# A change to a kernel

A Trainium2 kernel in raw Bass. Each change is traced through the code before it is run; then its result is given, and at the end why.

## The inputs

The reference program's inputs, by name, type and shape:

~~~text
x: float32 [6250, 256]
src: int32 [100000]
dst: int32 [100000]
edge_weight1: float32 [100000, 1]
L0_gnn_mW1: float32 [513, 256]
L0_gnn_mb1: float32 [256]
L0_gnn_ln_g: float32 [256]
L0_gnn_ln_b: float32 [256]
L0_gnn_mW2: float32 [256, 256]
L0_gnn_mb2: float32 [256]
L0_gnn_uW1: float32 [512, 256]
L0_gnn_ub1: float32 [256]
L0_gnn_uW2: float32 [256, 256]
L0_gnn_ub2: float32 [256]
L0_ffn_router_w: float32 [8, 256]
L0_ffn_w1: float32 [8, 256, 256]
L0_ffn_b1: float32 [8, 256]
L0_ffn_w2: float32 [8, 256, 256]
L0_ffn_b2: float32 [8, 256]
~~~

## The kernel

This version passes the check below. Parts that the changes do not touch are left out, as marked.

~~~python
from contextlib import ExitStack
import numpy as np
import concourse.bass as bass
from concourse import mybir
from concourse.alu_op_type import AluOpType as ALU
f32, bf16, i32 = mybir.dt.float32, mybir.dt.bfloat16, mybir.dt.int32
i16 = mybir.dt.int16
ACT = mybir.ActivationFunctionType
AX = mybir.AxisListType
P = 128
N, D, E, X = 6250, 256, 100000, 8
KC = D // P
NB = 125
BK = N // NB
EC = E // NB
CQ = 4
CF = 2 * CQ
GC = 50
NG = EC // GC
SB = 10
NS = GC // SB
# ... lines 22 to 26 left out
G = ((E + NG * BK * (CQ - 1)) // CQ + BK * (CT - 1)) // CT
PAIRS = -(-G // 2)
TB = 4
# ... lines 30 to 43 left out
assert BK * NB == N and EC * NB == E and NG * GC == EC and NS * SB == GC
# ... lines 45 to 47 left out
CB = 2
NC = GC // CB
# ... lines 50 to 77 left out
    last = (n - 1) // unroll
# ... lines 79 to 93 left out
def wait(eng, sem, value):
    if isinstance(value, int) and value <= 0:
        return
    eng.wait_ge(sem, value)
# ... lines 98 to 101 left out
def gnn_moe_kernel(nc, x, src, dst, edge_w, mW1, mb1, ln_g, ln_b, mW2, mb2, uW1, ub1, uW2, ub2,
                   router_w, w1, b1, w2, b2, out):
    ctx = ExitStack()
    with ctx:
        def sb(name, shape, dt=f32):
            return ctx.enter_context(nc.sbuf_tensor(name, shape, dt))
        def sem(name):
            return ctx.enter_context(nc.semaphore(name))
        ctx.enter_context(nc.allow_non_contiguous_dma(reason="small vectors laid along partitions"))
        recd = nc.dram_tensor("edge_records", (CH + NG * SPARE, CF), f32).ap()
# ... lines 112 to 134 left out
        ps = ctx.enter_context(nc.psum_tensor("ps", [P, 8, 512], f32))
        at = [0]
        def cut(floats, shape=None, dt=f32, restart=False, **dims):
# ... lines 138 to 151 left out
        def chunks(dt=f32):
            return cut(NG * BX, "p (g b) -> p g b", dt=dt, g=NG)
        nchi = chunks(i32)
        at[0] = 0
        nch, lc, before, delta, step_of, lcp, fresh = [chunks() for _ in range(7)]
        sel = [chunks() for _ in range(2)]
        ring_end = RI * SB * (P + 2 * LO)
        nchi = cut(NG * BX, "p (g b) -> p g b", dt=i32, g=NG)
        dsum = cut(NG * KQ, "p (g k) -> p g k", g=NG)
        jj = cut(NG * KQ, "p (g k) -> p g k", g=NG)
# ... lines 162 to 164 left out
        hi1 = cut(RI * SB * P, "p (r c n) -> p r c n", r=RI, c=SB)
        lov = cut(RI * SB * 2 * LO, "p (r c n f) -> p r c n f", r=RI, c=SB, n=LO)
        assert at[0] == ring_end
        lo1 = cut(2 * SB * LO // 2, "p (r c n) -> p r c n", dt=bf16, r=2, c=SB)
        prod = cut(2 * GC // NS * BK, "p (r c b) -> p r c b", r=2, c=SB)
        val = cut(EC * 2, "p (c f) -> p c f", f=2)
        onesf = cut(P)
        onesh = cut(P // 2, dt=bf16)
        trib = cut(P // 2, dt=bf16)
        pick = cut(NC, dt=bf16)[:, 0:2 * NC - 1]
        ahead = cut(NC + 1, dt=bf16)[:, 0:NC]
        spare = cut(NG)
# ... lines 177 to 201 left out
        tt = cut(NG * BK // 2, "p (g b) -> p g b", dt=bf16, g=NG)
        home = cut(NG * KQ, "p (g k) -> p g k", dt=i32, g=NG)
        ohb = ablk[:, :, :, :].rearrange("p b k n -> p (b k n)")
        ohl = rec[:, :, :].rearrange("p g f -> p (g f)").bitcast(bf16)
        def one_hot(g):
            flat = ohb[:, g * GC * BK:(g + 1) * GC * BK] if g < NG - 1 else ohl[:, 0:GC * BK]
            return flat.rearrange("p (c b) -> p c b", c=GC)
        prods = prod.rearrange("p r c b -> p (r c b)")
# ... lines 210 to 224 left out
        passed_pool = sem("passed_pool")
        passed_dve = sem("passed_dve")
        passed_act = sem("passed_act")
        src_in = sem("src_in")
        edges_in = sem("edges_in")
        x_in = sem("x_in")
        w_in = sem("w_in")
        w2_in = sem("w2_in")
        consts = sem("consts")
        zeros_set = sem("zeros_set")
        zeros_out = sem("zeros_out")
        pads_set = sem("pads_set")
        rk = sem("vector_chain")
        tri_ready = sem("tri_ready")
        oh_ready = sem("block_one_hots")
        cnt_ps = sem("counts_summed")
        tt_ps = sem("column_counts")
        tt_ready = sem("column_counts_copied")
        lc_ready = sem("chunk_starts")
        blk_ready = sem("blk_ready")
        blk_out = sem("blk_out")
        blk_in = sem("blk_in")
# ... lines 247 to 252 stand in the diff
        stat_mean = sem("row_means")
        stat_sq = sem("row_spreads")
        scat = [sem(f"scattered{i}") for i in range(RG)]
        scat_done = sem("scat_done")
        recl_in = sem("records_in")
        rows_ready = sem("rows_ready")
        rows_out = sem("rows_out")
        cols_ready = sem("columns_ready")
        cols_tr = sem("columns_turned")
        rel_copied = sem("rel_copied")
        dst_copied = sem("dst_copied")
        var_ready = sem("var_ready")
        std_ready = sem("std_ready")
        wcol_ready = sem("wcol_ready")
        wcol_out = sem("wcol_out")
        wcol_in = sem("wcol_in")
        w2g_ready = sem("w2g_ready")
        w2m_ready = sem("w2m_ready")
        bias_set = sem("bias_set")
        bias_ready = sem("bias_parts")
        hn_coef = sem("hn_coefficients")
        hn_ready = sem("hn_ready")
        hn_tr = sem("hn_tr")
        hnT_ready = sem("hnT_ready")
        ab_ready = sem("ab_ready")
# ... lines 278 to 283 left out
        u_ps = sem("u_ps")
        u_copied = sem("u_copied")
        u_stored = [sem("u_stored0"), sem("u_stored1")]
        LATE = BK - NG * NS // 2
        MID = BK - 2
        uouts = [uout, prods[:, 0:KC * 2 * NB].rearrange("p (k u n) -> p k u n", k=KC, u=2)]
        def late(t):
            return t >= BK - LATE
# ... lines 292 to 301 left out
        with nc.Block() as block:
            @block.sync
            def _(sp):
# ... lines 305 to 343 left out
                for t in range(BK - LATE):
                    stores(t)
                sp.wait_ge(sorted_ps, EC // SB)
                sp.dma_start(W2raw.rearrange("p (k n) -> p k n", k=KC),
                             mW2.rearrange("(k p) n -> p k n", p=P)).then_inc(w2_in, 16)
                for t in range(BK - LATE, MID):
# ... lines 350 to 370 left out
            def _(pool):
# ... lines 372 to 376 left out
                nc.gpsimd.memset(onesh, 1.0).then_inc(consts, 1)
                nc.gpsimd.memset(pick, 0.0).then_inc(consts, 1)
                nc.gpsimd.memset(ahead, 0.0).then_inc(consts, 1)
                nc.gpsimd.memset(tt[0:65], 0.0).then_inc(consts, 1)
# ... lines 381 to 384 left out
                nc.gpsimd.iota(jj, pattern=[[0, NG], [P, KQ]], base=0, channel_multiplier=1,
                               allow_small_or_imprecise_dtypes=True).then_inc(consts, 1)
                nc.gpsimd.iota(spare, pattern=[[SPARE, NG]], base=CH, channel_multiplier=0,
# ... lines 388 to 395 left out
                def after(ins):
                    made[0] += 1
                    ins.then_inc(bias_set, 1)
                    pool.wait_ge(bias_set, made[0])
                pool.wait_ge(w_in, 16 * 8)
                o, h = slice(0, 1), slice(0, 65)
                after(nc.gpsimd.tensor_copy(wcp[o, 0], w1c[o]))
                after(nc.gpsimd.tensor_tensor(w1c[o], w1c[o], wcp[o, 0], ALU.subtract))
                after(nc.gpsimd.tensor_copy(wcp[o, 1], w1c[o]))
                after(nc.gpsimd.tensor_tensor(w1c[o], w1c[o], wcp[o, 1], ALU.subtract))
                nc.gpsimd.tensor_copy(wcp[o, 2], w1c[o]).then_inc(wcol_ready, 1)
                after(nc.gpsimd.memset(mbp[h], 0.0))
                for k in range(3):
                    row = slice(32 * k, 32 * k + 1)
                    after(nc.gpsimd.tensor_copy(part[h], mb1b[h]))
                    nc.gpsimd.tensor_copy(mbp[row], part[row]).then_inc(bias_ready, 1)
                    pool.wait_ge(bias_ready, k + 1)
                    if k < 2:
                        after(nc.gpsimd.tensor_tensor(mb1b[h], mb1b[h], part[h], ALU.subtract))
                pool.wait_ge(home_ready, 1)
                pool.wait_ge(zeros_out, 64)
                for g in range(NG):
# ... lines 418 to 423 stand in the diff
                for i in range(RG):
                    pool.wait_ge(scat[i], 16 * KQ * (NG // RG))
                for p in TPARTS:
                    nc.gpsimd.dma_start(recl[p], recd[0:CH, :].rearrange("(t r) f -> t (r f)", t=TP)[p]).then_inc(recl_in, 16)
                pool.sem_inc(scat_done, 1)
                nc.gpsimd.memset(tabrow[:, 0:PADT], 0).then_inc(pads_set, 1)
                nc.gpsimd.memset(tabdve[:, 0:PADD], 0).then_inc(pads_set, 1)
            @block.vector
            def _(dve):
                done = [0]
                def link(ins):
                    done[0] += 1
                    ins.then_inc(rk, 1)
                    dve.wait_ge(rk, done[0])
                v = nc.vector
                def block_one_hots(g):
                    cols = blkf[e, g * GC:(g + 1) * GC]
                    v.tensor_tensor(one_hot(g)[e], cols.unsqueeze(2).to_broadcast([NB, GC, BK]),
                                    iota_f[e, 0:BK].unsqueeze(1).to_broadcast([NB, GC, BK]),
                                    ALU.is_equal).then_inc(oh_ready, 1)
                dve.wait_ge(src_in, 16)
                link(v.tensor_copy(srcf[e], srci[e]))
                link(v.tensor_scalar(blkf[e], srcf[e], -float(NB // 2), 1.0 / NB, ALU.add, ALU.mult))
# ... lines 447 to 449 left out
                for g in range(NG - 1):
                    block_one_hots(g)
                dve.wait_ge(zeros_out, 64)
                block_one_hots(NG - 1)
                v.tensor_copy(ahead[0:NC, :], tri[0:NC, 0:NC]).then_inc(tri_ready, 1)
                v.tensor_copy(trib, tri).then_inc(tri_ready, 1)
                for p in (32, 64):
                    v.memset(ahead[p:p + 1, :], float(CQ)).then_inc(tri_ready, 1)
                dve.wait_ge(edges_in, 32)
                link(v.scalar_tensor_tensor(out=relf[e], in0=blkf[e], scalar=-float(NB), in1=srcf[e],
                                            op0=ALU.mult, op1=ALU.add))
                link(v.tensor_scalar(relf[e], relf[e], 1.0, float(1 << 13), ALU.add, ALU.mult))
# ... lines 462 to 466 left out
                link(v.tensor_scalar(nchi[:, :, 0:BK].rearrange("p (h g) b -> p h g b", h=2),
                                     ps[:, 0:2, 0:NG // 2 * BK].rearrange("p h (g b) -> p h g b", g=NG // 2),
# ... lines 469 to 473 left out
                link(v.tensor_tensor_scan(lc.rearrange("p g b -> p (g b)"), fresh.rearrange("p g b -> p (g b)"),
                                          nch.rearrange("p g b -> p (g b)"), 0.0, ALU.mult, ALU.add))
# ... lines 476 to 480 left out
                v.tensor_copy(tt[32:33], step_of[32:33, :, 0:BK]).then_inc(lc_ready, 1)
                v.tensor_tensor(tt[64:65], lc[64:65, :, 0:BK], step_of[64:65, :, 0:BK], ALU.subtract).then_inc(lc_ready, 1)
                dve.wait_ge(lc_ready, 2)
                link(v.memset(before[:, 0, :], 0.0))
                for g in range(1, NG):
                    link(v.tensor_tensor(before[:, g, :], before[:, g - 1, :], nch[:, g - 1, :], ALU.add))
                link(v.tensor_tensor(tot, before[:, NG - 1, 0:BK], nch[:, NG - 1, 0:BK], ALU.add))
                link(v.tensor_scalar(ntilei, tot, float(CT - 1), None, ALU.add))
                link(v.tensor_scalar(ntilei, ntilei, 5, None, ALU.arith_shift_right))
                link(v.tensor_copy(ntile, ntilei))
                link(v.tensor_tensor_scan(start, onesf[:, 0:BK], ntile, 0.0, ALU.mult, ALU.add))
                link(v.tensor_tensor(start, start, ntile, ALU.subtract))
                ge = cmp.rearrange("p (k b) -> p k b", k=TABP)
                link(v.tensor_tensor(ge, start.unsqueeze(1).to_broadcast([P, TABP, BK]),
                                     gidx.unsqueeze(2).to_broadcast([P, TABP, BK]), ALU.is_le))
                link(v.tensor_reduce(out=tblk, in_=ge, axis=AX.X, op=ALU.add))
                v.tensor_scalar(tblki[:, 0], tblk, -1.0, float(3 * D), ALU.add, ALU.mult).then_inc(blk_ready, 1)
                v.tensor_scalar(tblki[:, 1], tblk, -1.0, float(D), ALU.add, ALU.mult).then_inc(blk_ready, 1)
                link(v.tensor_tensor(delta, before, lc, ALU.subtract))
                link(v.tensor_scalar(start, start, float(CT), None, ALU.mult))
                link(v.tensor_tensor(delta[:, :, 0:BK], delta[:, :, 0:BK], start.unsqueeze(1).to_broadcast([P, NG, BK]), ALU.add))
                link(v.tensor_copy(delta[:, :, BK], spare))
                link(v.tensor_copy(step_of[:, :, 0], delta[:, :, 0]))
                link(v.tensor_tensor(step_of[:, :, 1:BX], delta[:, :, 1:BX], delta[:, :, 0:BK], ALU.subtract))
                link(v.tensor_scalar(lcp, lc, pidn[:, 0:1], None, ALU.subtract))
                for k in range(KQ):
                    link(v.scalar_tensor_tensor(out=sel[k % 2], in0=lcp, scalar=float(P * k), in1=step_of,
                                                op0=ALU.is_le, op1=ALU.mult))
                    link(v.tensor_reduce(out=dsum[:, :, k], in_=sel[k % 2], axis=AX.X, op=ALU.add))
                link(v.tensor_tensor(home, dsum, jj, ALU.add))
                dve.sem_inc(home_ready, 1)
# ... lines 512 to 527 stand in the diff
                    link(v.tensor_scalar(ti[e], qi[e], 9, 2, ALU.arith_shift_right, ALU.logical_shift_left))
                    link(v.tensor_scalar(loi[e], qi[e], CQ - 1, None, ALU.bitwise_and))
                def split_b():
                    link(v.tensor_copy(hif[e], hii[e]))
                    link(v.tensor_tensor(lof[e], loi[e], ti[e], ALU.add))
                def operands(g, s):
                    m = g * NS + s
                    r = m % RI
                    wait(dve, sorted_ps, m - RI + 1)
                    wait(dve, lov_ready, m - 1)
                    cols = slice(s * SB, (s + 1) * SB)
                    v.tensor_tensor(lo1[e, m % 2], lof[e, cols].unsqueeze(2).to_broadcast([NB, SB, LO]),
                                    iota_f[e, 0:LO].unsqueeze(1).to_broadcast([NB, SB, LO]), ALU.is_equal).then_inc(rk, 1)
                    done[0] += 1
                    one = done[0]
                    v.tensor_tensor(hi1[e, r], hif[e, cols].unsqueeze(2).to_broadcast([NB, SB, P]),
                                    iota_f[e, :].unsqueeze(1).to_broadcast([NB, SB, P]), ALU.is_equal).then_inc(rk, 1)
                    done[0] += 1
                    dve.wait_ge(rk, one)
                    v.tensor_tensor(lov[e, r], lo1[e, m % 2].unsqueeze(3).to_broadcast([NB, SB, LO, 2]),
                                    val[e, g * GC + s * SB:g * GC + (s + 1) * SB, :].unsqueeze(2).to_broadcast([NB, SB, LO, 2]),
                                    ALU.mult).then_inc(lov_ready, 1)
                def second(t):
                    dve.wait_ge(b_copied, 2 * (t + 1))
                    wait(dve, c3_ready, t)
                    v.tensor_tensor(atmp[e], ps[e, ab_bank(t), 0:D], ablk[e, t, 0], ALU.subtract).then_inc(a_taken, 1)
                def third(t):
                    dve.wait_ge(c2_ready, t + 1)
                    v.tensor_tensor(ablk[e, t, 2], atmp[e], ablk[e, t, 1], ALU.subtract).then_inc(c3_ready, 1)
                def node_parts(m):
                    if m % 2 == 1 and m >= 3:
                        second((m - 3) // 2)
                    if m % 2 == 0 and m >= 4:
                        third((m - 4) // 2)
                dve.wait_ge(bias_ready, 3)
                dve.wait_ge(stat_sq, BK)
# ... lines 564 to 590 stand in the diff
                dve.wait_ge(w2_in, 16)
                for k in range(KC):
                    v.tensor_scalar(W2g[:, k], W2raw[:, k * D:(k + 1) * D], lng[:, k:k + 1], None,
                                    ALU.mult).then_inc(w2g_ready, 1)
                    v.tensor_scalar(lnbb[:, k], onesf, lnb[:, k:k + 1], None, ALU.mult).then_inc(w2g_ready, 1)
                dve.wait_ge(w2m_ready, 1)
                for k in range(KC):
                    v.scalar_tensor_tensor(out=W2c[:, k], in0=ps[:, 0, 0:D], scalar=-1.0 / D, in1=W2g[:, k],
                                           op0=ALU.mult, op1=ALU.add)
                link(v.tensor_tensor(b2c[:, :], b2c[:, :], ps[:, 1, 0:D], ALU.add))
                for t in range(BK - 5, MID):
                    third(t - 1)
                    second(t)
                dve.wait_ge(recl_in, 32)
                pairs = recl.rearrange("p (n f) -> p n f", f=2)
                link(v.tensor_copy(packi, pairs[:, :, 0]))
                link(v.tensor_scalar(relt.bitcast(i32), packi, 13, None, ALU.arith_shift_right))
                link(v.tensor_scalar(packi, packi, (1 << 13) - 1, None, ALU.bitwise_and))
                link(v.tensor_copy(dstt, packi))
                link(v.tensor_scalar(relt, relt.bitcast(i32), -1.0, None, ALU.add))
                dve.sem_inc(cols_ready, 1)
                v.tensor_copy(rowf[:, 0], relt).then_inc(rows_ready, 1)
                link(v.tensor_copy(rowf[:, 1], pairs[:, :, 1]))
# ... lines 614 to 628 left out
            def _(act):
                for h in range(2):
                    act.wait_ge(tt_ps, NG // 2 * (h + 1))
                    nc.scalar.activation(tt[0:NC, NG // 2 * h:NG // 2 * (h + 1), :],
                                         ps[0:NC, 6 + h, 0:NG // 2 * BK].rearrange("p (g b) -> p g b", b=BK),
# ... lines 634 to 645 left out
                def turned(t):
                    act.wait_ge(hn_tr, t + 1)
                    nc.scalar.activation(agg[:, t, 0:KC * NB], ps[:, u_bank(t), 0:KC * NB], ACT.Copy).then_inc(hnT_ready, 1)
                def update_half(t):
                    act.wait_ge(u_ps, t + 1)
# ... lines 651 to 654 left out
                def halves(t):
                    act.wait_ge(ab_ready, t + 1)
                    act.wait_ge(rank_taken, NS * (min((3 * D * (t + 1) - 1) // (GC * BK), NG - 2) + 1))
# ... lines 658 to 677 left out
                for m in range(NG * NS):
                    if m % NS == NS - 1:
                        g = m // NS
# ... lines 681 to 687 left out
                            second(t - 1)
                    else:
                        normal(t + 1)
                        update_half(t)
                        halves(t)
                normal(BK - LATE + 1)
                turned(BK - LATE)
                for t in range(BK - LATE, BK):
                    if t == MID:
                        act.wait_ge(cols_tr, 1)
                        for h in range(2):
                            nc.scalar.activation(rec[:, :, 0].rearrange("p (t k) -> p k t", k=TR)[:, 4 * h:4 * h + 4, :],
                                                 ps[:, h, 0:4 * TP].rearrange("p (k t) -> p k t", k=4),
                                                 ACT.Copy).then_inc(rel_copied, 1)
                    if t + 1 < BK:
                        turned(t + 1)
                    second(t - 1)
                    if t + 2 < BK:
                        normal(t + 2)
                    update_half(t)
                    halves(t)
                second(BK - 1)
# ... lines 710 to 732 stand in the diff
                    h, at_g = g // (NG // 2), g % (NG // 2) * BK
                    for c in range(GC):
                        w = NC - 1 - c // CB
                        last = t_.matmul(ps[0:NC, 6 + h, at_g:at_g + BK], pick[e, w:w + NC], one_hot(g)[e, c, :],
                                         start=(c == 0), stop=(c == GC - 1))
                    last.then_inc(tt_ps, 1)
                for h in range(2):
                    pe.wait_ge(tt_ready, h + 1)
                    t_.matmul(ps[:, h, 0:NG // 2 * BK], onesh[0:NC, :],
                              tt[0:NC, NG // 2 * h:NG // 2 * (h + 1), :].rearrange("p g b -> p (g b)"),
                              start=True, stop=True).then_inc(cnt_ps, 1)
                def turn(t):
                    pe.wait_ge(hn_ready, t + 1)
                    if not late(t - 1):
                        wait(pe, u_copied, t)
                    elif late(t - 2):
                        pe.wait_ge(u_copied, t - 1)
                    else:
                        pe.wait_ge(staged, NG)
                    for k in range(KC):
                        last = t_.transpose(ps[:, u_bank(t), k * NB:(k + 1) * NB], agg[e, t, k * P:(k + 1) * P], ident[e, e])
                    last.then_inc(hn_tr, 1)
                def products(t):
                    hT = agg[:, t, 0:KC * NB].rearrange("p (k n) -> p k n", k=KC)
                    pe.wait_ge(hnT_ready, t + 1)
                    for f in range(KC):
                        for k in range(KC):
                            last = t_.matmul(ps[:, u_bank(t), D + f * NB:D + (f + 1) * NB], uW1h[:, k, f * P:(f + 1) * P], hT[:, k, :],
                                             start=(k == 0), stop=(k == KC - 1))
                    last.then_inc(u_ps, 1)
                    last = t - late(t - 1)
                    wait(pe, a_taken, last)
                    wait(pe, b_copied, 2 * last)
                    for k in range(KC):
                        t_.matmul(ps[e, ab_bank(t), :], hT[:, k, :], W1ab[:, k, :], start=(k == 0), stop=False)
# ... lines 768 to 780 stand in the diff
                        pe.wait_ge(lov_ready, m + 1)
                        r = m % RI
                        for c in range(SB):
                            last = t_.matmul(ps[:, 5, 0:2 * LO], hi1[e, r, c, :],
                                             lov[e, r, c].rearrange("p n f -> p (n f)"),
                                             start=(s + c == 0), stop=(s * SB + c == GC - 1))
                        last.then_inc(sorted_ps, 1)
                        if m % 2 == 0:
# ... lines 789 to 794 stand in the diff
                    products(t)
                pe.wait_ge(w2g_ready, 2 * KC)
                for k in range(KC):
                    nc.tensor.matmul(ps[:, 0, 0:D], onesf, W2g[:, k], start=(k == 0), stop=(k == KC - 1))
                for k in range(KC):
                    last = nc.tensor.matmul(ps[:, 1, 0:D], lnbb[:, k], W2raw[:, k * D:(k + 1) * D],
                                            start=(k == 0), stop=(k == KC - 1))
                last.then_inc(w2m_ready, 1)
                for t in range(BK - 5, MID):
                    turn(t + 1)
                    products(t)
                pe.wait_ge(cols_ready, 1)
                for q, cols in enumerate((relt, dstt)):
                    for k in range(TR):
                        last = t_.transpose(ps[:, 2 * q + k // 4, k % 4 * TP:(k % 4 + 1) * TP], cols[:, k * P:(k + 1) * P],
                                            ident[0:TP, 0:TP])
                    last.then_inc(cols_tr, 1)
                for t in range(MID, BK):
                    if t + 1 < BK:
                        turn(t + 1)
                    products(t)
                pe.wait_ge(dst_copied, 2)
        RE, RB, RS, RT, RO, RQ = 4, 8, 8, 4, 2, 8
# ... lines 818 to 836 left out
        def messages():
            n_pairs, n_tails = PAIRS, TAILS
            own = []
            def sem(name):
                own.append(nc.alloc_semaphore(name=name))
                return own[-1]
# ... lines 843 to 857 left out
            with nc.Block() as block:
                @block.sync
                def _(sp):
                    def step(m):
                        r = m.mod(RO)
                        wait(sp, pe_steps, m.of(TB, TB - RO * TB))
                        cols = bass.ds(m.of(2 * TB * P), 2 * TB * P)
                        sp.dma_start(ohT[0:NB, r], srcd[0, cols].partition_broadcast(NB)).then_inc(rows_in[r], 16)
                        sp.dma_start(ohT[NB:P, r], wtd[:, cols]).then_inc(rows_in[r], 16)
                    pipeline(sp, n_tails, 0, RO, step, peel=2)
                @block.gpsimd
                def _(pool):
                    def gather(m):
# ... lines 871 to 874 left out
                        for u in range(2):
                            c = (r * 2 + u)
                            pool.indirect_dma_start(bg[:, r, u, :], None, dstd,
                                                    bass.IndirectOffsetOnAxis(ap=stage_i[:, c:c + 1], axis=0)).then_inc(gath[r], 16)
# ... lines 879 to 883 left out
                def _(dve):
# ... lines 885 to 897 left out
                    def norm(b, k, last):
# ... lines 899 to 906 left out
                        if k == 0:
                            ins = v.scalar_tensor_tensor(out=tmp, in0=ssum[:, now], scalar=1.0 / D ** 2, in1=ssum[:, now],
                                                         op0=ALU.mult, op1=ALU.mult)
                        elif k == 1:
                            ins = v.scalar_tensor_tensor(out=var, in0=ssq[:, now], scalar=1.0 / D, in1=tmp,
                                                         op0=ALU.mult, op1=ALU.subtract)
# ... lines 913 to 916 left out
                        elif k == 4:
                            ins = v.tensor_scalar(y.bitcast(i32), seed, -1.0, MAGIC, ALU.mult, ALU.add)
                        elif k == 5:
                            ins = v.tensor_scalar(hvar, var, -0.5, None, ALU.mult)
                        elif t == 0:
                            ins = v.tensor_tensor(tmp, y, y, ALU.mult)
                        elif t == 1:
                            ins = v.tensor_tensor(tmp, tmp, hvar, ALU.mult)
                        else:
                            ins = v.scalar_tensor_tensor(out=y, in0=tmp, scalar=1.5, in1=y, op0=ALU.add, op1=ALU.mult)
# ... lines 927 to 941 left out
                    def step(m):
# ... lines 943 to 961 left out
                        if z.within(n_pairs):
# ... lines 963 to 965 left out
                            for u in range(2):
                                last = v.scalar_tensor_tensor(out=zb[:, u], in0=ps[:, 5 + s, u * D:(u + 1) * D],
                                                              scalar=rstd[:, z.mod(RQ), u:u + 1], in1=b2c[:, :],
                                                              op0=ALU.mult, op1=ALU.add)
# ... lines 970 to 976 left out
                        if z.within(n_pairs):
                            v.tensor_tensor(eh[:, z.mod(RE)], iota_n[:, :].unsqueeze(1).to_broadcast([P, 2, NB]),
                                            rec[:, bass.ds(z.of(2), 2), 0:1].to_broadcast([P, 2, NB]),
# ... lines 980 to 1015 left out
                def _(pe):
                    t_ = nc.tensor
                    regs = [t_.alloc_register(f"block_of_tile{j}") for j in range(16)]
                    offs = [None] * 16
                    ablkf = ablk[:, :, :, :].rearrange("p b k n -> p (b k n)")
                    def enter(it):
                        if isinstance(it, int) and 8 * it >= n_pairs:
                            return
                        t_.load(regs, tabrow[0:1, bass.ds(it * 16 + PADT, 16)])
                        offs[:] = [t_.snap(r, min_val=0, max_val=(BK - 1) * 3 * D) for r in regs]
                    def step(m):
                        if m.within(n_pairs):
# ... lines 1028 to 1031 left out
                            for u in range(2):
                                o = offs[2 * m.mod(8) + u]
                                c = (2 * m.mod(TB) + u) * P
                                for k in range(3):
                                    last = t_.matmul(ps[:, 1 + s, u * D:(u + 1) * D], ohT[:, m.mod(8) // TB, c:c + P],
                                                     ablkf[:, bass.ds(o + k * D, D)], start=(k == 0), stop=(k == 2))
                        a = m - LM
                        if a.within(n_pairs):
# ... lines 1040 to 1042 left out
                            for u in range(2):
                                for k in range(KC):
                                    last = t_.matmul(ps[:, 5 + s, u * D:(u + 1) * D], sT[:, a.mod(RT), u, k], W2c[:, k],
                                                     start=(k == 0), stop=(k == KC - 1))
                        a = m - LX
                        if a.within(n_pairs):
# ... lines 1049 to 1051 left out
                            for u in range(2):
                                for k in range(KC):
                                    c = (u * KC + k) * P
                                    last = t_.transpose(ps[:, 3 + s, c:c + P], sa[:, a.mod(RS), u, k * P:(k + 1) * P], ident[:, :])
                        a = m - LG
                        if a.within(n_pairs):
# ... lines 1058 to 1060 left out
                            for u in range(2):
                                last = t_.matmul(ps[0:NB, (7, 0)[a.mod(2)], u * D:(u + 1) * D], eh[:, a.mod(RE), u], msg[:, a.mod(2), u],
# ... lines 1063 to 1099 left out
        cut(0, restart=True)
# ... lines 1101 to 1149 left out
        with nc.Block() as block:
# ... lines 1151 to 1199 left out
            def _(dve):
                v = nc.vector
                v.tensor_scalar(xscale[n_], mv1[n_, :, 1], 1.0, None, ALU.add).then_inc(xcoef, 1)
                v.scalar_tensor_tensor(out=xshift[n_], in0=mv1[n_, :, 0], scalar=-1.0, in1=mv1[n_, :, 1],
                                       op0=ALU.mult, op1=ALU.mult).then_inc(xcoef, 1)
                dve.wait_ge(xcoef, 2)
                def step(m):
                    s = m.mod(RP)
                    a = m - UT
                    if a.within(NP2):
                        dve.wait_ge(rstd3_ready, a.of(1, 1))
                        both = bass.ds(a.of(2), 2)
                        v.scalar_tensor_tensor(out=mv3[n_, both, 0], in0=pair3[a.mod(2)][n_, :, 0], scalar=-1.0,
                                               in1=mv3[n_, both, 1], op0=ALU.mult, op1=ALU.mult).then_inc(mv3_ready, 1)
# ... lines 1214 to 1242 left out
                    if m.within(NP2):
                        dve.wait_ge(xp_in[s], m.per(RP, 32, 32))
                        for u in range(2):
                            t = bass.ds(m.of(2, u), 1)
                            last = v.scalar_tensor_tensor(out=xh[m.mod(RH)][n_, u], in0=xp[s][n_, u], scalar=xscale[n_, t],
                                                          in1=ub2b[n_, :], op0=ALU.mult, op1=ALU.add)
# ... lines 1249 to 1294 left out
            def _(pe):
                t_ = nc.tensor
                pe.wait_ge(uw_in, 64)
                for k in range(KC):
                    last = t_.transpose(ps[:, 7, k * X:(k + 1) * X], rwr[0:X, k * P:(k + 1) * P], ident[0:X, 0:X])
                last.then_inc(rw_tr, 1)
                pe.wait_ge(rwT_ready, 1)
                def transposes(bank, rows, done):
                    for u in range(2):
                        for k in range(KC):
                            c = k * 2 * NB + u * NB
                            last = t_.transpose(ps[:, bank, c:c + NB], rows[n_, u, k * P:(k + 1) * P], ident[n_, n_])
                    last.then_inc(done, 1)
                def step(m):
# ... lines 1309 to 1314 left out
                    if a.within(NP2):
                        pe.wait_ge(y1_ready, a.of(1, 1))
                        wait(pe, x1_ready, a.of(1, 0))
                        for u in range(2):
                            for k in range(KC):
                                last = t_.matmul(ps[n_, 4, u * D:(u + 1) * D], y1T[a.mod(RP)][:, k, u * NB:(u + 1) * NB], uW2s[:, k],
# ... lines 1321 to 1323 left out
                    if a.within(NP2):
                        pe.wait_ge(aggT_ready, a.of(1, 1))
                        wait(pe, y1b_ready, a.of(1, 0))
                        for f in range(KC):
                            for k in range(KC):
                                last = t_.matmul(ps[:, 2, f * 2 * NB:(f + 1) * 2 * NB], uW1s[:, k, f * P:(f + 1) * P],
# ... lines 1330 to 1332 left out
                    if a.within(NP2):
                        pe.wait_ge(tT_ready, a.of(1, 1))
                        wait(pe, lg_ready, a.of(1, 0))
                        for u in range(2):
                            for k in range(KC):
                                last = t_.matmul(ps[n_, 5, u * X:(u + 1) * X], tT[a.mod(2)][:, k, u * NB:(u + 1) * NB], rws[:, k],
# ... lines 1339 to 1346 left out
        cut(0, restart=True)
# ... lines 1348 to 1373 left out
        with nc.Block() as block:
# ... lines 1375 to 1395 left out
            def _(dve):
                v = nc.vector
                done = [0]
                def link(ins):
                    done[0] += 1
                    ins.then_inc(tk, 1)
                    dve.wait_ge(tk, done[0])
                def wide(a):
                    return a[n_].unsqueeze(2).to_broadcast([NB, BK, X])
                iow = iox[n_].unsqueeze(1).to_broadcast([NB, BK, X])
                dve.wait_ge(iox_ready, 6)
                link(v.tensor_reduce(out=m1[n_], in_=lg[n_], axis=AX.X, op=ALU.max))
                v.tensor_tensor(lg[n_], lg[n_], wide(m1), ALU.subtract).then_inc(sh_ready, 1)
                dve.wait_ge(ex_ready, 1)
                link(v.tensor_reduce(out=rsum[n_], in_=pr[n_], axis=AX.X, op=ALU.add))
                link(v.reciprocal(rsum[n_], rsum[n_]))
                link(v.tensor_tensor(pr[n_], pr[n_], wide(rsum), ALU.mult))
                for top, oh in ((m1, oh1), (m2, oh2)):
                    link(v.tensor_reduce(out=top[n_], in_=pr[n_], axis=AX.X, op=ALU.max))
                    link(v.tensor_tensor(cand[n_], pr[n_], wide(top), ALU.is_lt))
                    link(v.scalar_tensor_tensor(out=cand[n_], in0=cand[n_], scalar=float(X), in1=iow,
                                                op0=ALU.mult, op1=ALU.add))
                    link(v.tensor_reduce(out=isel[n_], in_=cand[n_], axis=AX.X, op=ALU.min))
                    link(v.tensor_tensor(oh[n_], iow, wide(isel), ALU.is_equal))
                    if oh is oh1:
                        link(v.scalar_tensor_tensor(out=pr[n_], in0=oh[n_], scalar=-2.0, in1=pr[n_],
                                                    op0=ALU.mult, op1=ALU.add))
# ... lines 1423 to 1425 left out
                link(v.tensor_tensor(m1[n_], m1[n_], rsum[n_], ALU.mult))
                link(v.tensor_tensor(m2[n_], m2[n_], rsum[n_], ALU.mult))
                for k, oh in ((0, oh1), (1, oh2)):
                    link(v.tensor_copy(taken[n_, :, k, :], oh[n_].rearrange("p t e -> p e t")))
                v.tensor_reduce(out=xcnt[n_], in_=taken[n_].rearrange("p e k t -> p e (k t)"), axis=AX.X,
                                op=ALU.add).then_inc(xcnt_ready, 1)
                takf, slotf = (a.rearrange("p e k t -> p (e k t)") for a in (taken[n_], slot[n_]))
                link(v.tensor_tensor_scan(slotf, onex[n_], takf, 0.0, ALU.mult, ALU.add))
# ... lines 1434 to 1437 left out
                link(v.tensor_tensor_scan(xstart, onex[:, 0:X], xtiles, 0.0, ALU.mult, ALU.add))
                link(v.tensor_tensor(xstart, xstart, xtiles, ALU.subtract))
                link(v.tensor_scalar(xcmp, xstart, pidx, None, ALU.is_le))
                link(v.tensor_reduce(out=xtab, in_=xcmp, axis=AX.X, op=ALU.add))
                v.tensor_scalar(xtabi, xtab, -1.0, float(D), ALU.add, ALU.mult).then_inc(xtab_ready, 1)
                link(v.tensor_scalar(xbase[n_], xstart[n_], float(P), -1.0, ALU.mult, ALU.add))
# ... lines 1444 to 1446 left out
                link(v.tensor_tensor(slot[n_].rearrange("p e k t -> p e (k t)"), slot[n_].rearrange("p e k t -> p e (k t)"),
                                     xbase[n_].unsqueeze(2).to_broadcast([NB, X, K2 * BK]), ALU.add))
                link(v.tensor_tensor(slotf, slotf, takf, ALU.mult))
                link(v.tensor_reduce(out=xposf[n_].rearrange("p k t -> p (k t)"),
                                     in_=slot[n_].rearrange("p e k t -> p (k t) e"), axis=AX.X, op=ALU.add))
# ... lines 1452 to 1457 left out
            def _(pe):
                t_ = nc.tensor
                pe.wait_ge(xcnt_ready, 1)
                t_.matmul(ps[:, 4, 0:X], tri2[n_, :], xcnt[n_], start=True, stop=True).then_inc(xpre_ready, 1)
                t_.matmul(ps[:, 5, 0:X], ones2[n_], xcnt[n_], start=True, stop=True).then_inc(xpre_ready, 1)
# ... lines 1463 to 1465 left out
        cut(0, restart=True)
# ... lines 1467 to 1494 left out
        with nc.Block() as block:
# ... lines 1496 to 1505 left out
            def _(pool):
# ... lines 1507 to 1510 left out
                def route(m):
                    r = m.mod(RS)
                    wait_apart(pool, ts_ready, m.of(1, 1), passed_pool)
                    for k in range(K2):
                        pool.indirect_dma_start(xsd, bass.IndirectOffsetOnAxis(ap=tslot[:, r, k:k + 1], axis=0),
                                                ts[:, r, k], None).then_inc(ts_out[r], 16)
                pipeline(pool, BK, 0, RS, route)
                def step(m):
                    y = m - L2
                    if y.within(XP):
                        r = y.mod(RY)
                        wait_apart(pool, yb_ready, y.of(1, 1), passed_pool)
                        for u in range(2):
                            pool.indirect_dma_start(yd, bass.IndirectOffsetOnAxis(ap=xsr[:, y.mod(RX), u, D:XW], axis=0),
# ... lines 1525 to 1529 left out
            def _(dve):
                v = nc.vector
                def route(m):
# ... lines 1533 to 1536 left out
                    v.tensor_scalar(ts[n_, r, :, 0:D], agg[n_, t, :].to_broadcast([NB, K2, D]),
                                    mv3[n_, t, 1], mv3[n_, t, 0], ALU.mult, ALU.add).then_inc(ts_parts, 1)
# ... lines 1539 to 1592 left out
            def _(pe):
                t_ = nc.tensor
                regs = [t_.alloc_register(f"expert_of_tile{j}") for j in range(2 * (RX + L2))]
                offs = [None] * (2 * (RX + L2))
                def enter(it):
                    for j in range(2 * L2):
                        t_.reg_mov(regs[j], 0 if isinstance(it, int) and it == 0 else regs[2 * RX + j])
                    t_.load(regs[2 * L2:], tabrow[0:1, bass.ds(it * (2 * RX) + PADT, 2 * RX)])
                    offs[:] = [t_.snap(r, min_val=0, max_val=(X - 1) * D) for r in regs]
                def step(m):
                    b = m.c % RX if isinstance(m.it, int) else m.c - RX
                    if m.within(XP):
# ... lines 1605 to 1607 left out
                        for u in range(2):
                            for k in range(KC):
                                c = (u * KC + k) * P
                                last = t_.transpose(ps[:, 0, c:c + P], xs[:, r, u, k * P:(k + 1) * P], ident[:, :])
                        last.then_inc(xs_tr, 1)
                    a = m - L1
                    if a.within(XP):
                        pe.wait_ge(xsT_ready, a.of(1, 1))
                        wait(pe, hb_ready, a.of(1, 0))
                        for u in range(2):
                            o = offs[2 * (b + L2 - L1) + u]
                            for k in range(KC):
                                c = (u * KC + k) * P
                                last = t_.matmul(ps[:, 1, u * D:(u + 1) * D], xsT[:, a.mod(2), c:c + P], w1f[:, k, bass.ds(o, D)],
# ... lines 1622 to 1624 left out
                    if a.within(XP):
                        pe.wait_ge(hT_ready, a.of(1, 1))
                        wait(pe, yb_ready, a.of(1, 0))
                        for u in range(2):
                            o = offs[2 * b + u]
                            for k in range(KC):
                                c = (u * KC + k) * P
                                last = t_.matmul(ps[:, 3, u * D:(u + 1) * D], hT[:, a.mod(2), c:c + P], w2f[:, k, bass.ds(o, D)],
# ... lines 1633 to 1635 left out
                    if a.within(XP):
                        pe.wait_ge(hg_ready, a.of(1, 1))
                        wait(pe, hT_ready, a.of(1, 0))
                        for u in range(2):
                            for k in range(KC):
                                c = (u * KC + k) * P
                                last = t_.transpose(ps[:, 2, c:c + P], hg[:, a.mod(2), u, k * P:(k + 1) * P], ident[:, :])
# ... lines 1643 to 1645 left out
        cut(0, restart=True)
# ... lines 1647 to 1651 left out
        with nc.Block() as block:
# ... lines 1653 to 1674 left out
            def _(dve):
                v = nc.vector
                def step(m):
# ... lines 1678 to 1680 left out
                    for k in range(K2):
                        for u in range(2):
# ... lines 1683 to 1686 left out
                            v.scalar_tensor_tensor(out=acc[n_, r, u], in0=yin[n_, r, u, k], scalar=(m1, m2)[k][n_, t],
                                                   in1=before, op0=ALU.mult, op1=ALU.add).then_inc(acc_add, 1)
# ... lines 1689 to 1705 left out
~~~

## The check

Each version is built for the chip and then run in the instruction-level simulator with its race detector on. The run must end, and the outputs must be finite and agree with the reference within bounds. A version can fail by a data race, a semaphore race, a deadlock, NaN or inf, wrong values, a read of memory that it has not written, or a refusal by the build. The simulator fills memory that was never written with NaN and refuses most reads of bytes that still belong to an earlier tile.

## Change 1, to the kernel above

~~~diff
--- before.py
+++ after.py
@@ -247,6 +247,7 @@
         home_ready = sem("chunk_homes")
         rank_ps = sem("positions_summed")
         rank_taken = sem("positions_taken")
+        pos_ready = sem("positions_added_up")
         lov_ready = sem("sort_operands")
         sorted_ps = sem("columns_sorted")
         staged = sem("chunks_staged")
@@ -418,6 +419,9 @@
                     i = g % RG
                     pool.wait_ge(staged, g + 1)
                     for k in range(KQ):
+                        if g == NG - 1 and k > 0:
+                            t = BK - LATE + (k - 1) // 3
+                            pool.wait_ge((u_ps, ab_ready, hn_tr)[(k - 1) % 3], (t + 1, t + 1, t + 3)[(k - 1) % 3])
                         nc.gpsimd.indirect_dma_start(
                             recd, bass.IndirectOffsetOnAxis(ap=home[:, g, k:k + 1], axis=0),
                             stage[:, i, k * CF:(k + 1) * CF], None).then_inc(scat[i], 16)
@@ -512,16 +516,18 @@
                 qi, hii, ti, loi = small
                 pos, hif, lof = spot
                 made = [0]
-                def positions(g):
-                    dve.wait_ge(rank_ps, g + 1)
-                    for s in range(NS + 1):
-                        if s < NS:
-                            v.tensor_tensor(prod[e, s % 2], one_hot(g)[e, s * SB:(s + 1) * SB, :],
-                                            ps[e, s, 0:SB * BK].rearrange("p (c b) -> p c b", c=SB),
-                                            ALU.mult).then_inc(rank_taken, 1)
-                        if s > 0:
-                            dve.wait_ge(rank_taken, g * NS + s)
-                            link(v.tensor_reduce(out=pos[e, (s - 1) * SB:s * SB], in_=prod[e, (s - 1) % 2], axis=AX.X, op=ALU.add))
+                def take(g, s):
+                    m = g * NS + s
+                    dve.wait_ge(rank_ps, m + 1)
+                    wait(dve, pos_ready, m - 1)
+                    v.tensor_tensor(prod[e, s % 2], one_hot(g)[e, s * SB:(s + 1) * SB, :],
+                                    ps[e, s, 0:SB * BK].rearrange("p (c b) -> p c b", c=SB),
+                                    ALU.mult).then_inc(rank_taken, 1)
+                def add_up(g, s):
+                    dve.wait_ge(rank_taken, g * NS + s + 1)
+                    v.tensor_reduce(out=pos[e, s * SB:(s + 1) * SB], in_=prod[e, s % 2], axis=AX.X, op=ALU.add).then_inc(pos_ready, 1)
+                def whole(g):
+                    dve.wait_ge(pos_ready, (g + 1) * NS)
                     link(v.tensor_copy(qi[e], pos[e]))
                 def split_a():
                     link(v.tensor_scalar(hii[e], qi[e], 2, P - 1, ALU.arith_shift_right, ALU.bitwise_and))
@@ -564,27 +570,38 @@
                 link(v.tensor_scalar(mv1[e, :, 0], negm[e], -1.0, None, ALU.mult))
                 link(v.tensor_scalar(mv1[e, :, 1], sqs[e], 1.0 / D, None, ALU.mult))
                 v.tensor_scalar(mv1[e, :, 1], mv1[e, :, 1], EPS, None, ALU.add).then_inc(var_ready, 1)
-                positions(0)
+                for s in range(NS):
+                    take(0, s)
+                    if s > 0:
+                        add_up(0, s - 1)
+                add_up(0, NS - 1)
+                whole(0)
                 dve.wait_ge(std_ready, 1)
                 link(v.reciprocal(mv1[e, :, 1], mv1[e, :, 1]))
                 v.tensor_tensor(sqs[e], negm[e], mv1[e, :, 1], ALU.mult).then_inc(hn_coef, 1)
                 split_a()
                 split_b()
                 for g in range(NG):
-                    for s in range(NS - 2):
+                    more = g + 1 < NG
+                    for s in range(NS):
                         operands(g, s)
+                        if more and s < NS - 2:
+                            if s > 0:
+                                add_up(g + 1, s - 1)
+                            take(g + 1, s)
                         node_parts(g * NS + s)
-                    if g + 1 < NG:
-                        positions(g + 1)
-                    operands(g, NS - 2)
-                    node_parts(g * NS + NS - 2)
-                    if g + 1 < NG:
-                        split_a()
-                    operands(g, NS - 1)
-                    node_parts(g * NS + NS - 1)
-                    if g + 1 < NG:
-                        dve.wait_ge(lov_ready, (g + 1) * NS)
-                        split_b()
+                        if more and s == NS - 3:
+                            take(g + 1, NS - 2)
+                        if more and s == NS - 2:
+                            add_up(g + 1, NS - 3)
+                            take(g + 1, NS - 1)
+                            add_up(g + 1, NS - 2)
+                            add_up(g + 1, NS - 1)
+                            whole(g + 1)
+                            split_a()
+                        if more and s == NS - 1:
+                            dve.wait_ge(lov_ready, (g + 1) * NS)
+                            split_b()
                 for t in range(BK - LATE - 1, BK - 5):
                     third(t - 1)
                     second(t)
@@ -710,23 +727,19 @@
             @block.tensor
             def _(pe):
                 t_ = nc.tensor
-                def position_sums(g):
-                    wait(pe, rank_taken, g * NS)
-                    for s in range(NS):
-                        for j in range(s * NS, s * NS + NS):
-                            t_.matmul(ps[:, s, (j - s * NS) * CB * BK:(j + 1 - s * NS) * CB * BK],
-                                      ahead[0:65, j:j + 1].to_broadcast([65, P]),
-                                      tt[0:65, g, :].unsqueeze(1).to_broadcast([65, CB, BK]), start=(j == s * NS), stop=False)
-                    for s in range(NS):
-                        cols = ps[:, s, 0:SB * BK].rearrange("p (c r b) -> p c r b", r=CB, b=BK)
-                        t_.matmul(cols[:, :, 1, :], onesh[e, :],
-                                  one_hot(g)[e, s * SB:(s + 1) * SB, :].rearrange("p (c r) b -> p c r b", r=CB)[:, :, 0, :],
-                                  start=False, stop=False)
-                    for s in range(NS):
-                        last = t_.matmul(ps[:, s, 0:SB * BK], trib[e, :],
-                                         one_hot(g)[e, s * SB:(s + 1) * SB, :].rearrange("p c b -> p (c b)"),
-                                         start=False, stop=True)
-                    last.then_inc(rank_ps, 1)
+                def position_sums(g, s):
+                    wait(pe, rank_taken, (g - 1) * NS + s + 1)
+                    for j in range(s * NS, s * NS + NS):
+                        t_.matmul(ps[:, s, (j - s * NS) * CB * BK:(j + 1 - s * NS) * CB * BK],
+                                  ahead[0:65, j:j + 1].to_broadcast([65, P]),
+                                  tt[0:65, g, :].unsqueeze(1).to_broadcast([65, CB, BK]), start=(j == s * NS), stop=False)
+                    cols = ps[:, s, 0:SB * BK].rearrange("p (c r b) -> p c r b", r=CB, b=BK)
+                    t_.matmul(cols[:, :, 1, :], onesh[e, :],
+                              one_hot(g)[e, s * SB:(s + 1) * SB, :].rearrange("p (c r) b -> p c r b", r=CB)[:, :, 0, :],
+                              start=False, stop=False)
+                    t_.matmul(ps[:, s, 0:SB * BK], trib[e, :],
+                              one_hot(g)[e, s * SB:(s + 1) * SB, :].rearrange("p c b -> p (c b)"),
+                              start=False, stop=True).then_inc(rank_ps, 1)
                 pe.wait_ge(consts, 14)
                 for g in range(NG):
                     pe.wait_ge(oh_ready, g + 1)
@@ -768,13 +781,13 @@
                     t_.matmul(ps[e, ab_bank(t), 0:D], onesh[0:65, e], mbp[0:65], start=False, stop=True).then_inc(ab_ready, 1)
                 pe.wait_ge(tri_ready, 4)
                 pe.wait_ge(lc_ready, 2)
-                position_sums(0)
+                for g in range(2):
+                    for s in range(NS):
+                        position_sums(g, s)
                 pe.wait_ge(u_in, 16)
                 pe.wait_ge(w_in, 16 * 8)
                 pe.wait_ge(bias_ready, 3)
                 for g in range(NG):
-                    if g + 1 < NG:
-                        position_sums(g + 1)
                     wait(pe, staged, g)
                     for s in range(NS):
                         m = g * NS + s
@@ -789,6 +802,10 @@
                             turn(m // 2)
                         else:
                             products(m // 2)
+                        if g + 2 < NG and s > 0:
+                            position_sums(g + 2, s - 1)
+                    if g + 2 < NG:
+                        position_sums(g + 2, NS - 1)
                 turn(BK - LATE)
                 for t in range(BK - LATE, BK - 5):
                     turn(t + 1)
~~~

### Trace

1. Hunks in order.
 - A new semaphore `pos_ready`.
 - In the Pool scatter loop, for `g == NG - 1` and `k > 0`, waits on `u_ps`, `ab_ready` or `hn_tr`.
 - `positions(g)` on Vector becomes `take`, `add_up` and `whole`, touching PSUM banks 0 to 4, `prod[., s % 2]`, `pos`, `qi`, `rank_ps`, `rank_taken` and `pos_ready`.
 - The Vector main loop interleaves those pieces with `operands` and `node_parts`.
 - `position_sums(g)` on Tensor becomes `position_sums(g, s)`, one bank each, and `rank_ps` now counts to NG*NS.
 - The Tensor prologue issues groups 0 and 1. The main loop issues group g + 2.

2. Constants. BK = 50, EC = 800, GC = 50, NG = 16, NS = 5, CB = 2, NC = 25, LATE = 50 - 40 = 10, MID = 48. In `position_sums(g, s)`, j runs from 5s to 5s+4, with 100 columns each, so 500 fp32 fit one bank. `start=(j == s * NS)` falls on the first matmul into bank s. The Trainium skill's PSUM page says a first matmul clears the written bits of the whole 2 KiB bank, and that later ones overwrite clear columns and add on set ones. The other four j pieces therefore overwrite, then `onesh` and `trib` add. The group is no longer interleaved with other position banks. The sort's open group sits in bank 5, so no clear reaches it.

3. Can Tensor overwrite bank s before Vector has read it? `wait(pe, rank_taken, (g - 1) * NS + s + 1)`: for (0, s) the value is at most 0, so it is skipped; for (1, 0) it is 1; for (2, 3) it is 9; for (15, 4) it is 75. Increments of `rank_taken` come from `take` in order m = g*NS + s, so the count reached is exactly that of `take(g-1, s)`. Banks 0 and 1 held the counts before that. Their reader is the linked `nchi` copy, which precedes both `lc_ready` increments, and Tensor waits `lc_ready` 2. The bank turnover is ordered.

4. Does `take` read a finished bank? It waits `rank_ps` >= m+1, and the increment is on the `trib` matmul of (g, s). The TensorE page states that matmuls complete in program order, and the increments follow the order m = 0, 1, 2 and so on in both the prologue and the main loop: (g+2, 0..3) at s = 1..4, then (g+2, 4) after the loop. With two groups issued ahead, the count matches.

5. `prod` has two halves, chosen by s % 2, while NS is odd. `take(g+1, 0)` uses half 0, as `take(g, 4)` just did. Its own wait, `pos_ready` >= m-1, covers only `add_up` of m-2, so the read by `add_up(g, 4)` is not covered by that line. The suspicion is a write over an unfinished read across groups. Program order: `take(g+1, 0)` comes after `whole(g)`, whose first line is `dve.wait_ge(pos_ready, (g + 1) * NS)`. For g = 0 that is 5, which includes `add_up(0, 4)`. That line supplies the ordering the other one lacks.

6. Within a group, say g+1 = 1. s = 0: `take` 5. s = 1: `add_up` 5, `take` 6 (wait 5, skipping nothing needed, because its half was last used by m = 3). s = 2: `add_up` 6, `take` 7 (`pos_ready` 6, so `add_up` 5 is done), then `take` 8 after `node_parts` (wait 7, so `add_up` 6 is done). s = 3: `add_up` 7, `take` 9 (wait 8), `add_up` 8, `add_up` 9, `whole` waits 10. Each `pos_ready` value waited is already issued earlier on the same queue, so Vector never waits on its own future. Each `add_up` waits `rank_taken` = m+1, so the read after write through `prod` has a semaphore.

7. `pos`, `qi` and the split temporaries. `add_up(g+1, 0)` writes `pos` after the linked copy `v.tensor_copy(qi[e], pos[e])` of group g. `split_a` is linked and writes `hii`, `ti` and `loi`, which `operands` does not read; it reads `hif` and `lof`. `split_b` still comes after `lov_ready` >= (g+1)*NS at s = 4. The layout of `spot` is in lines left out, but the unpacking gives separate `pos`, `hif` and `lof`, and group g+1's `pos` was already written before the last two `operands` of group g.

8. Deadlock between Tensor and Vector. In Tensor's group g at step s, after `lov_ready` m+1, the request is `take(g+1, s-1)`. s = 1..3: that `take` is in Vector's iteration s-1, ahead of `operands(g, s)`, which Tensor has already seen finish. s = 4: `take(g+1, 3)` is at the end of iteration 2, earlier still. After the loop: `take(g+1, 4)` is in iteration 3, ahead of `operands(g, 4)`. Vector's `take(g+1, .)` needs sums that Tensor issued in group g-1 or the prologue. The requests therefore run backwards in time only.

9. The remaining Vector waits. `node_parts(m)` for odd m needs `b_copied` from `products((m-3)//2)`, which Tensor issues at m-2; the sums before it on Tensor ask for still older takes. ACT's `halves(t)` waits `rank_taken`: t = 0 asks 5, t = 3 asks 10, t = 39 asks 5*(30719//2500 + 1) = 65. At t = 3 (m = 7) group 1's takes were all issued during group 0. The value still means the whole group was read, and `rank_ps` implies Tensor had finished reading that one-hot.

10. Prologue: `position_sums(1, s)` waits `take(0, s)`, which stands behind `bias_ready` 3, `stat_sq` and earlier Vector work. Previously the same dependency preceded the first sort. `bias_ready` comes from Pool ahead of its scatters, and nothing printed there needs Tensor past the prologue. `stat_sq`'s producer is left out. The moved `u_in` and `w_in` waits guard only products.

11. Pool's new waits. KQ is left out, but `ti` = (q >> 9) << 2 over about 6400 positions points to 13. Then k = 1..12 gives t = 40..43, with `u_ps` and `ab_ready` up to 44 and `hn_tr` 43..46. `hn_tr` 46 is `turn(45)`, issued at t = 44 in Tensor's loop `range(BK - LATE, BK - 5)`, before the `w2g_ready` wait. Does that path need group 15's scatter? `turn(41)` waits `staged` NG, which ACT gives before this scatter. Vector's `recl_in` wait and Tensor's `cols_ready` wait come later. SP's stores feeding `u_stored` are printed after `sorted_ps` 80 only; the body of `stores` is left out. No cycle is seen. All three semaphores are raised by Tensor alone, in order.

12. Late reuse of `prods` and banks 0 to 4. The last `add_up(15, 4)` is waited by `whole(15)`, before `operands(15, .)`. Tensor's late products come after `lov_ready` 80, so ACT's late writes into `uouts[1]` follow it. The later matmuls into `ps[:, 0]` wait `w2g_ready`, later still on Vector.

13. Operands: `tensor_tensor` has one PSUM input, and `tensor_reduce` stays in SBUF. One semaphore is added; the total is left out.

14. Weighing: no fault was found. The riskiest new access is `take(g+1, 0)` into `prod` half 0, closed by `dve.wait_ge(pos_ready, (g + 1) * NS)` in `whole`. What remains is the Pool waits against unprinted lines, where a hang would be the likely fault. The forecast is a pass.

Verdict before the run: it passes the check (chance of passing: 88 in 100).

### Result

The version passed the check.

## Why change 1 passed

A near version deadlocked:

~~~text
DeadlockException: Deadlock detected!
simulate(): machine quiescent with 46 timeline(s) still parked — deadlock:
  core 0 I-1222: parked on SemWait { wait: SyncWait { sync_type: semaphore, id: 125, ant_name: Some("positions_added_up"), wait_mode: sem_ge_imm, wait_value: Some(1), wait_reg: None }, receive_overhead_ns: 7 }
  core 0 I-2912: parked on SemWait { wait: SyncWait { sync_type: semaphore, id: 152, ant_name: Some("hn_coefficients"), wait_mode: sem_ge_imm, wait_value: Some(1), wait_reg: None }, receive_overhead_ns: 8 }
[cut]
~~~

From that version to this one:

~~~diff
--- before.py
+++ after.py
@@ -573,7 +573,6 @@
                 for s in range(NS):
                     take(0, s)
-                    if s > 1:
-                        add_up(0, s - 2)
-                add_up(0, NS - 2)
+                    if s > 0:
+                        add_up(0, s - 1)
                 add_up(0, NS - 1)
                 whole(0)
~~~

The tight place is the prologue of group 0. `take(g, s)` contains `wait(dve, pos_ready, m - 1)`, which, within a group, guards the half `prod[e, s % 2]` against its previous reader. For m = 0 and 1 the value is at most 0 and is skipped. `take(0, 2)` waits for 1, which only `add_up(0, 0)` on the same Vector queue can give, so that call must stand earlier in program order.

With `if s > 0:` and `add_up(0, s - 1)`, `add_up(0, 0)` follows `take(0, 1)` and precedes `take(0, 2)`. Then `take(0, 3)` waits for 2 and `take(0, 4)` for 3, each with its `add_up` already issued.

The near version had `if s > 1:` and `add_up(0, s - 2)`, so `add_up(0, 0)` stood behind `take(0, 2)`, which waited for it. The message shows an instruction parked on `positions_added_up` with wait value 1, which fits only `take(0, 2)`. The other, on `hn_coefficients` at 1, is likely a downstream wait: `hn_coef` is raised after `whole(0)`.

The rule comes from the code: an in-order queue cannot wait on an increment from its own later instruction. In the main loop, `add_up(g + 1, s - 2)` likewise precedes `take(g + 1, s)` for s = 2, 3 and 4, and for s = 0 and 1 the wait in `whole(g)` has already covered the value.

On a chip. No chip run of this version is shown, and a pass in the simulator leaves that open.

The trace in hindsight. The forecast was right. Step 6 came nearest to deciding it: it walks the `pos_ready` waits for group 1 (values 5 to 8 for m = 6 to 9, and 10 in `whole`). The prologue, where the near version broke, was not walked; step 6's general sentence covers it without the count for m = 2, 3, 4, which is 1, 2, 3. One sentence is inexact: step 11 says that SP's stores are printed after `sorted_ps` 80 only, but the printed loop `for t in range(BK - LATE):` calls `stores(t)` before that wait, and the stores for later t are in left-out lines. 

Steps 9 to 12 rest partly on left-out lines: the producer of `stat_sq`, the body of `stores`, `u_bank`. In step 11, KQ = 13 was inferred. The pass settles, for the simulator, the doubt about a hang in Pool's new waits.

To carry over. When one loop is split into pieces that wait on each other's semaphore on one in-order queue, count the wait value of each trip in the prologue as well as the steady loop, and check that the piece giving it is issued earlier.
